# A change to a kernel

A Trainium2 kernel in raw Bass. Each change is traced through the code before it is run; then its result is given, and at the end why.

## The inputs

The reference program's inputs, by name, type and shape:

~~~text
x: float32 [2, 256, 512]
ctx_1024: float32 [2, 512, 128]
mask_SxS2_ff0: float32 [256, 512]
L0_attn_q_weight: float32 [512, 512]
L0_attn_q_scale: float32 [512]
L0_attn_k_weight: float32 [128, 512]
L0_attn_k_scale: float32 [128]
L0_attn_v_weight: float32 [128, 512]
L0_attn_v_scale: float32 [128]
L0_attn_o_weight: float32 [512, 512]
L0_attn_o_scale: float32 [512]
L0_ffn_qweight: int32 [8, 512, 16]
L0_ffn_lut4: float32 [512, 16]
L0_ffn_lut8: float32 [512, 256]
L0_ffn_bias: float32 [512]
~~~

## The kernel

This version passes the check below. Parts that the changes do not touch are left out, as marked.

~~~python
from contextlib import ExitStack
import concourse.bass as bass
from concourse import mybir
F32 = mybir.dt.float32
BF16 = mybir.dt.bfloat16
I32 = mybir.dt.int32
ALU = mybir.AluOpType
ACT = mybir.ActivationFunctionType
AX = mybir.AxisListType
P = 128
B, S, D = 2, 256, 512
T2 = 512
H, G, HD = 32, 8, 16
R = H // G
N = B * S
NT = N // P
DT = D // P
QT = S // P
KV = G * HD
VW = 32
Q_PART = (0, 0, 1, 1, 0, 2)
K_PART = (0, 1, 0, 1, 2, 0)
SLOTS = len(Q_PART)
KR = SLOTS * HD
EPS = 1e-5
LOWEST = -3.4e38
LUT = 16
PLANES = 4
# ... lines 29 to 38 stand in the diff
    return u // G % B
def group(u):
    return u % G
def key_tiles(u):
    return (T2 if layer(u) else S) // P
def first_chunk(u):
    return sum(key_tiles(v) for v in range(u))
def fills(u):
# ... lines 47 to 84 stand in the diff
        def sem(name):
            return stack.enter_context(nc.semaphore(name))
        ident = sb("ident", [P, P])
        ones = sb("ones", [P, P])
        xT = sb("xT", [P, DT, N])
        wqT = sb("wqT", [P, DT, D])
        wkvT = sb("wkvT", [P, DT, 2 * KV])
        woT = sb("woT", [P, DT, D])
        x = sb("x", [P, NT, D])
        O = sb("O", [P, NT, D])
        QA = sb("QA", [P, H, N], BF16)
        KA1 = sb("KA1", [P, G, N], BF16)
        KA2 = sb("KA2", [P, G, B * T2], BF16)
        V1 = sb("V1", [P, NT, G, VW])
        V2 = sb("V2", [P, B * T2 // P, G, VW])
        SM = sb("SM", [P, SM_RING, R * QT, T2])
        PTs = sb("PTs", [P, PT_RING, R * S])
        maskq = sb("maskq", [P, QT, T2])
        mx = sb("mx", [P, SM_RING, R * QT])
        rsum = sb("rsum", [P, QT, R, 1])
# ... lines 105 to 115 stand in the diff
        parts = sb("parts", [P, 3, DT, P], BF16)
        tmp = sb("tmp", [P, D])
        stats = sb("stats", [P, 6])
# ... lines 119 to 132 stand in the diff
        c_parts = O[:].rearrange("p a d -> p (a d)").bitcast(BF16)[:, 0:3 * B * T2].rearrange("p (s n) -> p s n", s=3)
        bits = QA[:].rearrange("p h n -> p (h n)").bitcast(I32).rearrange(
            "p (o c w b) -> p o c w b", o=DT, c=PLANES, w=WORDS)
        OT = wkvT[:, 0, :]
# ... lines 137 to 148 stand in the diff
        dq2 = nc.dram_tensor("dq2", (NT, 3, D, P), BF16, kind="Internal").ap()
        ld_planes = sem("ld_planes")
# ... lines 151 to 157 stand in the diff
        ld_mask = sem("ld_mask")
        ld_lut = sem("ld_lut")
        const_ready = sem("const_ready")
        pool_own = sem("pool_own")
        dve_own = sem("dve_own")
# ... lines 163 to 172 stand in the diff
        c_split = sem("c_split")
        v2_ready = sem("v2_ready")
        dq_written = sem("dq_written")
        dk_written = sem("dk_written")
        dc_written = sem("dc_written")
        qa_ready = sem("qa_ready")
# ... lines 179 to 182 left out
        sub_done = sem("sub_done")
        t_full = sem("t_full")
        exp_done = sem("exp_done")
        pv_done = sem("pv_done")
# ... lines 187 to 193 stand in the diff
        parts_sent = sem("parts_sent")
        qa2_ready = sem("qa2_ready")
        w_ready = sem("w_ready")
        wT_ready = sem("wT_ready")
        y_ready = sem("y_ready")
        y_sent = sem("y_sent")
        block = stack.enter_context(nc.Block())
        def dma_tile(eng, dst, src, s):
# ... lines 202 to 231 stand in the diff
            sp.wait_ge(dc_written, 48)
            for s in range(SLOTS):
                dma_tile(sp, KA2[s * HD:(s + 1) * HD, :, :], dk2[K_PART[s]].rearrange("(g d) n -> d g n", d=HD), ka2_ready)
            for t in range(NT):
                sp.wait_ge(x1_split, t + 1)
                for s in range(3):
                    dma_tile(sp, dq2[t, s].rearrange("(o p) n -> p o n", p=P), parts[:, s], parts_sent)
                sp.wait_ge(parts_sent, 48 * (t + 1))
                sp.wait_ge(a_full, first_fill(G * (t // QT + 1)))
# ... lines 241 to 243 left out
            for t in range(NT):
                sp.wait_ge(y_ready, t + 1)
                dma_tile(sp, out[t * P:(t + 1) * P, :], O[:, t, :], y_sent)
            sp.wait_ge(y_sent, 16 * NT)
        @block.gpsimd
        def _(pool):
            own = [0]
            def link(ins):
                own[0] += 1
                ins.then_inc(pool_own, 1)
                pool.wait_ge(pool_own, own[0])
            nc.gpsimd.memset(ones[:], 1.0)
            link(nc.gpsimd.memset(ident[:], 0.0))
            nc.gpsimd.affine_select(out=ident[:], in_=ident[:], compare_op=ALU.not_equal, fill=1.0, base=0,
                                    pattern=[[-1, P]], channel_multiplier=1).then_inc(const_ready, 1)
            link(nc.gpsimd.memset(V1[:], 0.0))
            nc.gpsimd.memset(V1[:, :, :, HD:HD + 1], 1.0).then_inc(const_ready, 1)
            pool.wait_ge(ld_ctx, 32)
# ... lines 262 to 264 left out
            nc.gpsimd.tensor_tensor(c_parts[:, 2], cT, c_parts[:, 1], ALU.subtract).then_inc(c_split, 1)
            pool.wait_ge(dk_written, 48)
            link(nc.gpsimd.memset(V2[:], 0.0))
            link(nc.gpsimd.memset(V2[:, :, :, HD:HD + 1], 1.0))
            nc.gpsimd.tensor_copy(V2[:, :, :, 0:HD], cN.rearrange("p (t g d) -> p t g d", g=G, d=HD)).then_inc(v2_ready, 1)
            def shift(u):
                keys = key_tiles(u) * P
                for i in range(R * QT):
                    pool.wait_ge(sm_ready, R * QT * u + i + 1)
                    row = SM[:, u % SM_RING, i, 0:keys]
# ... lines 275 to 280 stand in the diff
            def link(ins):
# ... lines 282 to 344 stand in the diff
            own = [0]
            def link(ins):
                own[0] += 1
                ins.then_inc(dve_own, 1)
                dve.wait_ge(dve_own, own[0])
            vec = nc.vector
            dve.wait_ge(ld_planes, 16)
            for i in range(BITS):
                ins = vec.tensor_scalar(bits[:, :, :, :, i].rearrange("p o c w -> p (o c w)"),
                                        planes[:].rearrange("p o c w -> p (o c w)"), i, 1,
                                        ALU.logical_shift_right, ALU.bitwise_and)
            link(ins)
            plane = [bits[:, :, c].rearrange("p o w b -> p o (w b)") for c in range(PLANES)]
            vec.scalar_tensor_tensor(out=code[:, 0], in0=plane[1], scalar=2.0, in1=plane[0], op0=ALU.mult, op1=ALU.add)
# ... lines 359 to 372 stand in the diff
                link(vec.tensor_copy(dst[1], src))
# ... lines 374 to 404 stand in the diff
                        entry = lut[:, o, j:j + 1]
                        if j == 0:
                            ins = vec.tensor_scalar(w_low[:, o], code[:, 0, o], entry, None, ALU.mult)
                        else:
                            ins = vec.scalar_tensor_tensor(out=w_low[:, o], in0=code[:, j % 2, o], scalar=entry,
                                                           in1=w_low[:, o], op0=ALU.mult, op1=ALU.add)
                        if j == LUT - 1:
                            ins.then_inc(w_ready, 1)
                            yield
                        else:
                            yield link(ins) if o == DT - 1 else ins
            def maxima(u, i):
# ... lines 417 to 423 stand in the diff
                else:
                    for q in range(QT):
# ... lines 426 to 435 stand in the diff
                for q in range(QT):
                    ins = vec.tensor_tensor(
                        O[:, t + q, group(u) * R * HD:(group(u) + 1) * R * HD].rearrange("p (r d) -> p r d", r=R),
# ... lines 439 to 482 stand in the diff
                for i in range(fills(u)):
                    maxima(u, i)
            for u in range(UNITS):
                ahead = fills(u + 2) if u + 2 < UNITS else 0
# ... lines 487 to 528 stand in the diff
                if i == 0:
                    if layer(u):
                        pe.wait_ge(ka2_ready, 16 * SLOTS)
# ... lines 532 to 538 stand in the diff
                    pe.wait_ge(q_out, 1)
                else:
                    pe.wait_ge(v_out, NT)
                if layer(u):
                    h, q = g * R + i // QT, i % QT
                    tok = b * S + q * P
                    last = mm(PA[:, f % 2, :], QA[0:KR, h, tok:tok + P], KA2[0:KR, g, b * T2:(b + 1) * T2], start=True, stop=True)
                else:
                    for q in range(QT):
                        tok = b * S + q * P
                        last = mm(PA[:, f % 2, q * S:(q + 1) * S], QA[0:KR, g * R + i, tok:tok + P],
                                  KA1[0:KR, g, b * S:(b + 1) * S], start=True, stop=True)
                last.then_inc(a_full, 1)
            def scored(f):
                n = first_fill(B * G)
# ... lines 554 to 574 stand in the diff
                if u == B * G and k == 0:
                    pe.wait_ge(v2_ready, 1)
                for r in range(R):
                    last = mm(PO[VW * r:VW * (r + 1), 0:S], V[:, batch(u) * key_tiles(u) + k, group(u), :],
# ... lines 579 to 633 stand in the diff
            for u in range(UNITS):
                ahead = fills(u + 2) if u + 2 < UNITS else 0
                for k in range(key_tiles(u)):
                    turn(u, k)
                    for i in range(k * ahead // key_tiles(u), (k + 1) * ahead // key_tiles(u)):
                        scores(u + 2, i)
                    if k >= 1:
# ... lines 641 to 653 stand in the diff
    import numpy as np
    import concourse.bacc as bacc
    from concourse.bass_utils import run_bass_kernel_spmd
    a = {k: np.asarray(v) for k, v in inputs.items()}
    x = a["x"].reshape(N, D)
    wk, wv = a["L0_attn_k_weight"], a["L0_attn_v_weight"]
# ... lines 660 to 669 stand in the diff
    nc = bacc.Bacc("TRN2", target_bir_lowering=False, num_devices=1)
    arrays, args = {}, []
    for name, v in lay.items():
        v = np.ascontiguousarray(v)
        arrays[f"in_{name}"] = v
        args.append(nc.dram_tensor(f"in_{name}", v.shape, mybir.dt.from_np(v.dtype), kind="ExternalInput").ap())
    out = nc.dram_tensor("out_0", (N, D), F32, kind="ExternalOutput").ap()
    kernel_body(nc, *args, out)
    r = run_bass_kernel_spmd(nc, [arrays], core_ids=[0])
    return r.results[0]["out_0"].reshape(B, S, D)
~~~

## The check

Each version is built for the chip and then run in the instruction-level simulator with its race detector on. The run must end, and the outputs must be finite and agree with the reference within bounds. A version can fail by a data race, a semaphore race, a deadlock, NaN or inf, wrong values, a read of memory that it has not written, or a refusal by the build. The simulator fills memory that was never written with NaN and refuses most reads of bytes that still belong to an earlier tile. The race detector takes semaphore waits and drains, with what follows from them, as order. Queue order serves between TensorE's matmuls and transposes, except in the row-tile case below; on another engine it does not order a compute instruction's write after an earlier compute instruction's read, whatever the distance. It also counts as data races, when nothing orders them, two engines on one PSUM bank and 32-partition quadrant, reads included; two matmuls from different row tiles of one tiling mode into one bank and quadrant; and two Pool instructions in which different Q7 cores both read or both write the same 16 partitions, the cores being counted from each operand's start partition. A wait on an engine's compute instruction covers its earlier compute instructions. Most reads of SBUF or PSUM bytes last written under another tensor's name are refused, padding included.

## Change 1, to the kernel above

~~~diff
--- before.py
+++ after.py
@@ -29,10 +29,13 @@
 BITS = 32
 WORDS = D // BITS
 NORM2 = 64.0 * 64.0
+STEPS = (2, 2)
 LUT_STEPS = (1, 1)
 UNITS = 2 * B * G
 SM_RING = 3
 PT_RING = 3
+T_RING = 3
+Q_SENDS = ((0, 0, 1), (0, 1, 2), (0, 2, 4), (1, 0, 4))
 def layer(u):
     return u // (B * G)
 def batch(u):
@@ -47,38 +50,25 @@
     return R * QT if layer(u) else R
 def first_fill(u):
     return sum(fills(v) for v in range(u))
-def kernel_body(nc, x_tok, x_T, wq_T, wq, wkv_T, wkv, wo_T, wo, scales_in,
+def kernel_body(nc, x_tok, x_T, wq_T, wkv_T, wo_T, scales_in, v_scale, o_scale,
                 ctx, ctx_T, mask, qweight, lut4, lut8, bias, out):
-    SIDE = {(u, k): [] for u in range(UNITS) for k in range(key_tiles(u))}
-    SIDE[(UNITS, 0)] = []
+    SIDE = {c: [] for c in range(first_chunk(UNITS) + 1)}
     for b in range(B):
         for n, t in enumerate(range(b * QT, (b + 1) * QT)):
-            at = G * (b + 1) + 1
-            k = n * key_tiles(at) // QT
-            SIDE[(at, k)].append(("turn_o", t))
-            SIDE[(at + 1, k)].append(("project_o", t))
-            SIDE[(at + 2, k)].append(("turn_x1", t))
-            SIDE[(at + 3, k)].append(("split_x1", t))
-            at = B * G + G * (b + 1) + 1
-            if b < B - 1:
-                SIDE[(at, k)].append(("norm_x2", t))
-                SIDE[(at + 1, 2 * n)].append(("turn_x2", t))
-                SIDE[(at + 2, 2 * n)].append(("ffn", t))
+            at = first_chunk(G * (b + 1) + 1)
+            SIDE[at + 2 * n].append(("turn_o", t))
+            SIDE[at + 2 * n + 1].append(("project_o", t))
+            SIDE[at + 2 * QT + n].append(("turn_x1", t))
+            at = first_chunk(B * G + G * (b + 1) + 1) if b < B - 1 else first_chunk(UNITS)
+            late = b < B - 1
+            SIDE[at].append(("norm_x2", t))
+            SIDE[at + (4 + n) * late].append(("turn_x2", t))
+            SIDE[at + (6 + n) * late].append(("ffn", t))
+    SIDE[first_chunk(UNITS)].sort(key=lambda s: ("norm_x2", "turn_x2", "ffn").index(s[0]))
     for o in range(DT):
-        SIDE[(3 * G + 1, o)].append(("turn_w", o))
-    last = range((B - 1) * QT, B * QT)
-    SIDE[(UNITS, 0)] = [(what, t) for what in ("norm_x2", "turn_x2", "ffn") for t in last]
-    NOT_PM = ("norm_x2", "split_x1")
-    uses = []
-    for u in range(UNITS):
-        for k in range(key_tiles(u)):
-            uses += [s for s in SIDE[(u, k)] if s[0] not in NOT_PM]
-        if u >= 1:
-            uses.append(("turn_unit", u - 1))
-    uses.append(("turn_unit", UNITS - 1))
-    uses += [s for s in SIDE[(UNITS, 0)] if s[0] not in NOT_PM]
-    PM_USE = {k: n for n, k in enumerate(uses)}
-    assert len(PM_USE) == len(uses)
+        SIDE[first_chunk(3 * G + 1) + o].append(("turn_w", o))
+    order = [s for c in sorted(SIDE) for s in SIDE[c] if s[0] != "norm_x2"]
+    PS_USE = {what: n for n, what in enumerate(order)}
     with ExitStack() as stack:
         def sb(name, shape, dt=F32):
             return stack.enter_context(nc.sbuf_tensor(name, shape, dt))
@@ -105,11 +95,10 @@
         idx = sb("idx", [P, DT, D], BF16)
         code = sb("code", [P, 2, DT, D], BF16)
         lut = sb("lut", [P, DT, LUT])
+        vo_scales = maskq[:].rearrange("p q t -> p (q t)")[:, 0:KV + D]
         planes = sb("planes", [P, DT, PLANES, WORDS], I32)
-        scl = sb("scl", [P, 16])
-        mean = sb("mean", [P, 16])
-        sv = sb("sv", [P, KV])
-        so = sb("so", [P, D])
+        scl = sb("scl", [P, DT + 1])
+        wsum = sb("wsum", [P, DT + 1])
         biasb = sb("biasb", [P, D])
         oT = sb("oT", [P, DT, P])
         xq = sb("xq", [P, 2, DT, P])
@@ -119,14 +108,20 @@
         mv = sb("mv", [P, 2])
         var = sb("var", [P, 1])
         root = sb("root", [P, 4])
-        wq_n = SM[:, 0].rearrange("p a t -> p (a t)")[:, 0:DT * D].rearrange("p (o i) -> p o i", o=DT)
-        wkv_n = SM[:, 0].rearrange("p a t -> p (a t)")[:, DT * D:DT * D + 2 * D].rearrange("p (o i) -> p o i", o=2)
-        wo_n = SM[:, 1].rearrange("p a t -> p (a t)")[:, 0:DT * D].rearrange("p (o i) -> p o i", o=DT)
-        cT = SM[:, 1].rearrange("p a t -> p (a t)")[:, DT * D:DT * D + B * T2]
-        cN = SM[:, 1].rearrange("p a t -> p (a t)")[:, DT * D + B * T2:DT * D + 2 * B * T2]
-        qf = SM[:, 2].rearrange("p a t -> p (a t)")[:, 0:DT * N].rearrange("p (o n) -> p o n", o=DT)
-        kf = SM[:, 2].rearrange("p a t -> p (a t)")[:, DT * N:DT * N + N]
-        diag = SM[:, 2].rearrange("p a t -> p (a t)")[:, (DT + 1) * N:(DT + 1) * (N + P)].rearrange("p (o n) -> p o n", o=DT + 1)
+        def free(slot, start, size):
+            return SM[:, slot].rearrange("p a t -> p (a t)")[:, start:start + size]
+        wq_raw = free(0, 0, DT * D).rearrange("p (i o) -> p i o", i=DT)
+        wkv_raw = free(0, DT * D, DT * 2 * KV).rearrange("p (i o) -> p i o", i=DT)
+        abs_q = free(0, DT * (D + 2 * KV), D)
+        abs_kv = free(0, DT * (D + 2 * KV) + D, 2 * KV)
+        wo_raw = free(1, 0, DT * D).rearrange("p (i o) -> p i o", i=DT)
+        cT = free(1, DT * D, B * T2)
+        cN = free(1, DT * D + B * T2, B * T2)
+        qf = free(2, 0, DT * N).rearrange("p (o n) -> p o n", o=DT)
+        kf = free(2, DT * N, N)
+        abs_o = free(2, (DT + 1) * N, D)
+        sv = free(2, (DT + 2) * N, KV)
+        so = free(2, (DT + 3) * N, D)
         pt_flat = PTs[:].rearrange("p a t -> p (a t)").bitcast(BF16)
         q_parts = pt_flat[:, 0:3 * DT * N].rearrange("p (s o n) -> p s o n", s=3, o=DT)
         k_parts = V2[:].rearrange("p a g v -> p (a g v)").bitcast(BF16)[:, 0:3 * N].rearrange("p (s n) -> p s n", s=3)
@@ -137,12 +132,14 @@
         x2T = wkvT[:, 1:3, :].rearrange("p a (b n) -> p (a b) n", n=P)
         w_low = xT
         w_lowT = wqT
-        PT = stack.enter_context(nc.psum_tensor("PT", [P, 2, R * S], F32))
+        PT = stack.enter_context(nc.psum_tensor("PT", [P, T_RING, 512], F32))
         PA = stack.enter_context(nc.psum_tensor("PA", [P, 2, 512], F32))
         PO = stack.enter_context(nc.psum_tensor("PO", [P, 512], F32))
         PM = stack.enter_context(nc.psum_tensor("PM", [P, 512], F32))
-        def q_psum(o):
-            return PT[:, o // 2, (o % 2) * N:(o % 2 + 1) * N]
+        PS = stack.enter_context(nc.psum_tensor("PS", [P, 512], F32))
+        def q_psum(b, o):
+            bank = 2 * b + o // 2
+            return (PS[:] if bank == 3 else PT[:, bank, :])[:, (o % 2) * S:(o % 2 + 1) * S]
         dq1 = nc.dram_tensor("dq1", (3, D, N), BF16, kind="Internal").ap()
         dk1 = nc.dram_tensor("dk1", (3, KV, N), BF16, kind="Internal").ap()
         dk2 = nc.dram_tensor("dk2", (3, KV, B * T2), BF16, kind="Internal").ap()
@@ -151,7 +148,7 @@
         ld_x = sem("ld_x")
         ld_wq = sem("ld_wq")
         ld_wkv = sem("ld_wkv")
-        ld_nat = sem("ld_nat")
+        ld_scales = sem("ld_scales")
         ld_wo = sem("ld_wo")
         ld_xn = sem("ld_xn")
         ld_ctx = sem("ld_ctx")
@@ -163,10 +160,11 @@
         act_own = sem("act_own")
         bits_done = sem("bits_done")
         signs = sem("signs")
+        abs_ready = sem("abs_ready")
+        sums_ready = sem("sums_ready")
         scales = sem("scales")
+        wo_scaled = sem("wo_scaled")
         q_ready = sem("q_ready")
-        sv_ready = sem("sv_ready")
-        sv_done = sem("sv_done")
         q_out = sem("q_out")
         v_out = sem("v_out")
         q_split = sem("q_split")
@@ -187,7 +185,8 @@
         po_free = sem("po_free")
         pm_full = sem("pm_full")
         pm_free = sem("pm_free")
-        o_ready = sem("o_ready")
+        ps_full = sem("ps_full")
+        ps_free = sem("ps_free")
         x1_ready = sem("x1_ready")
         x2_ready = sem("x2_ready")
         x1_split = sem("x1_split")
@@ -202,30 +201,33 @@
             eng.dma_start(dst, src).then_inc(s, 16)
         @block.sync
         def _(sp):
-            dma_tile(sp, planes[:], qweight[:, :, 0:PLANES, :], ld_planes)
+            dma_tile(sp, wkv_raw, wkv_T.rearrange("(t p) n -> p t n", p=P), ld_wkv)
             dma_tile(sp, xT[:], x_T.rearrange("(t p) n -> p t n", p=P), ld_x)
-            dma_tile(sp, wqT[:], wq_T.rearrange("(t p) n -> p t n", p=P), ld_wq)
-            dma_tile(sp, wkvT[:], wkv_T.rearrange("(t p) n -> p t n", p=P), ld_wkv)
-            dma_tile(sp, x[:], x_tok.rearrange("(t p) d -> p t d", p=P), ld_xn)
-            dma_tile(sp, woT[:], wo_T.rearrange("(t p) n -> p t n", p=P), ld_wo)
-            dma_tile(sp, maskq[:], mask.rearrange("(t p) k -> p t k", p=P), ld_mask)
+            dma_tile(sp, wq_raw, wq_T.rearrange("(t p) n -> p t n", p=P), ld_wq)
+            dma_tile(sp, cT, ctx_T, ld_ctx)
+            dma_tile(sp, cN.rearrange("p (t d) -> p t d", d=KV), ctx.rearrange("(t p) d -> p t d", p=P), ld_ctx)
+            dma_tile(sp, wo_raw, wo_T.rearrange("(t p) n -> p t n", p=P), ld_wo)
             dma_tile(sp, lut[:], lut4, ld_lut)
+            dma_tile(sp, biasb[:], bias.rearrange("(a o) -> a o", a=1).broadcast_to([P, D]), ld_lut)
             sp.wait_ge(q_split, 1)
             for s in range(3):
                 dma_tile(sp, dk1[s], k_parts[:, s, :], dk_written)
             sp.wait_ge(dk_written, 48)
             for s in range(SLOTS):
                 dma_tile(sp, KA1[s * HD:(s + 1) * HD, :, :], dk1[K_PART[s]].rearrange("(g d) n -> d g n", d=HD), ka1_ready)
-            for b in range(B):
-                tok = slice(b * S, (b + 1) * S)
-                sp.wait_ge(q_split, 2 + b)
+            sp.wait_ge(bits_done, 1)
+            for n, (b, o0, o1) in enumerate(Q_SENDS):
+                tok, rows = slice(b * S, (b + 1) * S), slice(o0 * P, o1 * P)
+                sp.wait_ge(q_split, 2 + n)
                 for s in range(3):
-                    dma_tile(sp, dq1[s, :, tok].rearrange("(o p) n -> p o n", p=P), q_parts[:, s, :, tok], dq_written)
-                sp.wait_ge(dq_written, 48 * (b + 1))
-                if b == 0:
-                    sp.wait_ge(bits_done, 1)
+                    dma_tile(sp, dq1[s, rows, tok].rearrange("(o p) n -> p o n", p=P), q_parts[:, s, o0:o1, tok], dq_written)
+                sp.wait_ge(dq_written, 48 * (n + 1))
                 for s in range(SLOTS):
-                    dma_tile(sp, QA[s * HD:(s + 1) * HD, :, tok], dq1[Q_PART[s], :, tok].rearrange("(h d) n -> d h n", d=HD), qa_ready)
+                    dma_tile(sp, QA[s * HD:(s + 1) * HD, o0 * P // HD:o1 * P // HD, tok],
+                             dq1[Q_PART[s], rows, tok].rearrange("(h d) n -> d h n", d=HD), qa_ready)
+            sp.wait_ge(scales, 4)
+            dma_tile(sp, maskq[:], mask.rearrange("(t p) k -> p t k", p=P), ld_mask)
+            dma_tile(sp, x[:], x_tok.rearrange("(t p) d -> p t d", p=P), ld_xn)
             sp.wait_ge(c_split, 1)
             for s in range(3):
                 dma_tile(sp, dk2[s], c_parts[:, s, :], dc_written)
@@ -275,6 +277,11 @@
                     nc.gpsimd.tensor_scalar(row, row, -1.0, mx[:, u % SM_RING, i:i + 1], ALU.mult, ALU.add).then_inc(sub_done, 1)
             for u in range(UNITS):
                 shift(u)
+                if u == 0:
+                    pool.wait_ge(signs, 3)
+                    pool.wait_ge(scales, 4)
+                    for i in range(DT):
+                        nc.gpsimd.tensor_tensor(woT[:, i, :], woT[:, i, :], so, ALU.mult).then_inc(wo_scaled, 1)
         @block.scalar
         def _(act):
             own = [0]
@@ -282,63 +289,63 @@
                 own[0] += 1
                 ins.then_inc(act_own, 1)
                 act.wait_ge(act_own, own[0])
-            dma_tile(act, wq_n, wq.rearrange("(t p) i -> p t i", p=P), ld_nat)
-            dma_tile(act, wkv_n, wkv.rearrange("(t p) i -> p t i", p=P), ld_nat)
-            dma_tile(act, scl[:, 0:10], scales_in, ld_nat)
-            dma_tile(act, wo_n, wo.rearrange("(t p) i -> p t i", p=P), ld_nat)
-            dma_tile(act, cT, ctx_T, ld_ctx)
-            dma_tile(act, cN.rearrange("p (t d) -> p t d", d=KV), ctx.rearrange("(t p) d -> p t d", p=P), ld_ctx)
-            dma_tile(act, biasb[:], bias.rearrange("(a o) -> a o", a=1).broadcast_to([P, D]), ld_lut)
+            dma_tile(act, planes[:], qweight[:, :, 0:PLANES, :], ld_planes)
+            dma_tile(act, scl[:], scales_in, ld_scales)
+            dma_tile(act, vo_scales[:, 0:KV], v_scale.rearrange("(a o) -> a o", a=1).broadcast_to([P, KV]), ld_scales)
+            dma_tile(act, vo_scales[:, KV:KV + D], o_scale.rearrange("(a o) -> a o", a=1).broadcast_to([P, D]), ld_scales)
+            act.wait_ge(ld_wkv, 16)
+            nc.scalar.activation(wkvT[:], wkv_raw, ACT.Sign).then_inc(signs, 1)
             act.wait_ge(ld_wq, 16)
-            nc.scalar.activation(wqT[:], wqT[:], ACT.Sign).then_inc(signs, 1)
-            act.wait_ge(ld_wkv, 16)
-            nc.scalar.activation(wkvT[:], wkvT[:], ACT.Sign).then_inc(signs, 1)
+            nc.scalar.activation(wqT[:], wq_raw, ACT.Sign).then_inc(signs, 1)
             act.wait_ge(scales, 1)
             act.wait_ge(q_ready, 1)
-            nc.scalar.activation(kf, PA[:, 0, :], ACT.Copy, scale=scl[:, 4:5]).then_inc(q_out, 1)
-            for o in range(DT):
-                act.wait_ge(q_ready, 2 + o)
-                nc.scalar.activation(qf[:, o], q_psum(o), ACT.Copy, scale=scl[:, o:o + 1]).then_inc(q_out, 1)
+            nc.scalar.activation(kf, PA[:, 0, :], ACT.Copy, scale=wsum[:, 4:5]).then_inc(q_out, 1)
+            act.wait_ge(scales, 2)
+            for b in range(B):
+                for o in range(DT):
+                    act.wait_ge(q_ready, 2 + b * DT + o)
+                    nc.scalar.activation(qf[:, o, b * S:(b + 1) * S], q_psum(b, o), ACT.Copy,
+                                         scale=wsum[:, o:o + 1]).then_inc(q_out, 1)
             act.wait_ge(ld_wo, 16)
-            nc.scalar.activation(woT[:], woT[:], ACT.Sign).then_inc(signs, 1)
+            nc.scalar.activation(woT[:], wo_raw, ACT.Sign).then_inc(signs, 1)
             def exps(u, k):
                 c = first_chunk(u) + k
-                act.wait_ge(t_full, c + 1)
                 if c >= PT_RING:
                     act.wait_ge(pv_done, c - PT_RING + 1)
                 else:
-                    act.wait_ge(dq_written, 48 * B)
-                nc.scalar.activation(PTs[:, c % PT_RING, :], PT[:, c % 2, :], ACT.Exp, scale=-1.0).then_inc(exp_done, 1)
+                    act.wait_ge(dq_written, 48 * len(Q_SENDS))
+                for j in range(2):
+                    act.wait_ge(t_full, 2 * c + j + 1)
+                    nc.scalar.activation(PTs[:, c % PT_RING, j * 512:(j + 1) * 512], PT[:, (2 * c + j) % T_RING, :],
+                                         ACT.Exp, scale=-1.0).then_inc(exp_done, 1)
             def unload(u):
                 act.wait_ge(pv_done, first_chunk(u + 1))
                 if u >= 1:
-                    act.wait_ge(pm_full, PM_USE[("turn_unit", u - 1)] + 1)
+                    act.wait_ge(pm_full, u)
                 nc.scalar.activation(OT, PO[:, 0:S], ACT.Copy).then_inc(po_free, 1)
             def side(what, t):
-                if what == "turn_o":
-                    act.wait_ge(pm_full, PM_USE[(what, t)] + 1)
-                    nc.scalar.activation(oT2[t % 2], PM[:].rearrange("p (o n) -> p o n", o=DT), ACT.Copy).then_inc(pm_free, 1)
+                if what not in ("turn_o", "turn_x1", "turn_x2", "turn_w"):
+                    return
+                act.wait_ge(ps_full, PS_USE[(what, t)] + 1)
+                turned = PS[:].rearrange("p (o n) -> p o n", o=DT)
+                if what in ("turn_o", "turn_x2"):
+                    nc.scalar.activation(oT2[t % 2], turned, ACT.Copy).then_inc(ps_free, 1)
                 if what == "turn_x1":
-                    act.wait_ge(pm_full, PM_USE[(what, t)] + 1)
                     if t >= 2:
                         act.wait_ge(x1_split, t - 1)
-                    nc.scalar.activation(xq[:, t % 2], PM[:].rearrange("p (o n) -> p o n", o=DT), ACT.Copy, scale=0.25).then_inc(pm_free, 1)
-                if what == "turn_x2":
-                    act.wait_ge(pm_full, PM_USE[(what, t)] + 1)
-                    nc.scalar.activation(oT2[t % 2], PM[:].rearrange("p (o n) -> p o n", o=DT), ACT.Copy).then_inc(pm_free, 1)
+                    nc.scalar.activation(xq[:, t % 2], turned, ACT.Copy, scale=HD ** -0.5).then_inc(ps_free, 1)
                 if what == "turn_w":
-                    act.wait_ge(pm_full, PM_USE[(what, t)] + 1)
-                    nc.scalar.activation(w_lowT[:, :, t * P:(t + 1) * P], PM[:].rearrange("p (i n) -> p i n", i=DT), ACT.Copy).then_inc(pm_free, 1)
+                    nc.scalar.activation(w_lowT[:, :, t * P:(t + 1) * P], turned, ACT.Copy).then_inc(ps_free, 1)
             oT2 = (oT[:], x2T)
             for u in range(UNITS):
                 for k in range(key_tiles(u)):
                     exps(u, k)
                     if k == 0 and u >= 1:
                         unload(u - 1)
-                    for what, t in SIDE[(u, k)]:
+                    for what, t in SIDE[first_chunk(u) + k]:
                         side(what, t)
             unload(UNITS - 1)
-            for what, t in SIDE[(UNITS, 0)]:
+            for what, t in SIDE[first_chunk(UNITS)]:
                 side(what, t)
         @block.vector
         def _(dve):
@@ -359,14 +366,18 @@
             link(vec.scalar_tensor_tensor(out=code[:, 1], in0=plane[3], scalar=2.0, in1=plane[2], op0=ALU.mult, op1=ALU.add))
             vec.scalar_tensor_tensor(out=idx[:], in0=code[:, 1], scalar=4.0, in1=code[:, 0], op0=ALU.mult,
                                      op1=ALU.add).then_inc(bits_done, 1)
-            dve.wait_ge(ld_nat, 16 * 4)
-            vec.tensor_reduce(mean[:, 0:4], wq_n, AX.X, ALU.add, apply_absolute_value=True)
-            link(vec.tensor_reduce(mean[:, 4:6], wkv_n, AX.X, ALU.add, apply_absolute_value=True))
-            link(vec.tensor_scalar(mean[:, 0:6], mean[:, 0:6], 1.0 / D, 1e-8, ALU.mult, ALU.max))
-            link(vec.tensor_tensor(scl[:, 0:6], scl[:, 0:6], mean[:, 0:6], ALU.mult))
-            vec.tensor_scalar(scl[:, 0:4], scl[:, 0:4], HD ** -0.5, None, ALU.mult).then_inc(scales, 1)
-            dve.wait_ge(const_ready, 1)
-            vec.tensor_scalar(diag[:, DT, :], ident[:], scl[:, 5:6], None, ALU.mult).then_inc(scales, 1)
+            for n, (raw, total, landed) in enumerate(((wkv_raw, abs_kv, ld_wkv), (wq_raw, abs_q, ld_wq))):
+                dve.wait_ge(landed, 16)
+                vec.tensor_reduce(total, raw.rearrange("p i o -> p o i"), AX.X, ALU.add,
+                                  apply_absolute_value=True).then_inc(abs_ready, 1)
+            def scale(total, given, extra, out_):
+                link(vec.tensor_scalar(out_, total, 1.0 / D, 1e-8, ALU.mult, ALU.max))
+                return vec.scalar_tensor_tensor(out=out_, in0=out_, scalar=extra, in1=given, op0=ALU.mult, op1=ALU.mult)
+            dve.wait_ge(ld_scales, 16 * 3)
+            dve.wait_ge(sums_ready, 1)
+            scale(PM[:, DT:DT + 1], scl[:, 4:5], 1.0, wsum[:, 4:5]).then_inc(scales, 1)
+            dve.wait_ge(sums_ready, 2)
+            scale(PM[:, 0:DT], scl[:, 0:4], HD ** -0.5, wsum[:, 0:4]).then_inc(scales, 1)
             def split(src, dst, done):
                 link(vec.tensor_copy(dst[0], src))
                 link(vec.tensor_tensor(src, src, dst[0], ALU.subtract))
@@ -374,31 +385,26 @@
                 vec.tensor_tensor(dst[2], src, dst[1], ALU.subtract).then_inc(done, 1)
             dve.wait_ge(q_out, 1)
             split(kf, [k_parts[:, s] for s in range(3)], q_split)
-            dve.wait_ge(q_out, 1 + DT)
-            for b in range(B):
+            for b, o0, o1 in Q_SENDS:
+                dve.wait_ge(q_out, 1 + b * DT + o1)
                 tok = slice(b * S, (b + 1) * S)
-                split(qf[:, :, tok], [q_parts[:, s, :, tok] for s in range(3)], q_split)
-            dve.wait_ge(sv_ready, 1)
-            vec.tensor_copy(sv[:], PM[:, 0:KV]).then_inc(sv_done, 1)
-            dve.wait_ge(sv_done, 1)
+                split(qf[:, o0:o1, tok], [q_parts[:, s, o0:o1, tok] for s in range(3)], q_split)
+            link(scale(PM[:, P:P + KV], vo_scales[:, 0:KV], 1.0, sv))
             dve.wait_ge(const_ready, 2)
-            dve.wait_ge(q_ready, 2 + DT)
+            dve.wait_ge(q_ready, 2 + B * DT)
             for t in range(NT):
                 vec.tensor_tensor(V1[:, t, :, 0:HD], PA[:, 1, t * KV:(t + 1) * KV].rearrange("p (g d) -> p g d", g=G),
-                                  sv[:].rearrange("p (g d) -> p g d", g=G), ALU.mult).then_inc(v_out, 1)
-            link(vec.tensor_reduce(mean[:, 6:10], wo_n, AX.X, ALU.add, apply_absolute_value=True))
-            link(vec.tensor_scalar(mean[:, 6:10], mean[:, 6:10], 1.0 / D, 1e-8, ALU.mult, ALU.max))
-            link(vec.tensor_tensor(scl[:, 6:10], scl[:, 6:10], mean[:, 6:10], ALU.mult))
-            for o in range(DT):
-                ins = vec.tensor_scalar(diag[:, o, :], ident[:], scl[:, 6 + o:7 + o], None, ALU.mult)
-            ins.then_inc(scales, 1)
-            dve.wait_ge(sv_ready, 2)
-            vec.tensor_copy(so[:], PO[:]).then_inc(sv_done, 1)
+                                  sv.rearrange("p (g d) -> p g d", g=G), ALU.mult).then_inc(v_out, 1)
+            dve.wait_ge(ld_wo, 16)
+            vec.tensor_reduce(abs_o, wo_raw.rearrange("p i o -> p o i"), AX.X, ALU.add,
+                              apply_absolute_value=True).then_inc(abs_ready, 1)
+            dve.wait_ge(sums_ready, 3)
+            scale(PO[:], vo_scales[:, KV:KV + D], 1.0, so).then_inc(scales, 2)
             dve.wait_ge(c_split, 1)
             dve.wait_ge(v2_ready, 1)
             def weights():
                 dve.wait_ge(ld_lut, 32)
-                dve.wait_ge(q_ready, 2 + DT)
+                dve.wait_ge(q_ready, 2 + B * DT)
                 for j in range(LUT):
                     yield link(vec.tensor_scalar(code[:, j % 2], idx[:], float(j), None, ALU.is_equal))
                     for o in range(DT):
@@ -417,7 +423,7 @@
                 f = first_fill(u) + i
                 dve.wait_ge(a_full, f + 1)
                 if u >= SM_RING:
-                    dve.wait_ge(t_full, first_chunk(u - SM_RING + 1))
+                    dve.wait_ge(t_full, 2 * first_chunk(u - SM_RING + 1))
                 if layer(u):
                     vec.tensor_tensor_reduce(SM[:, u % SM_RING, i, :], PA[:, f % 2, :], maskq[:, i % QT, :], 1.0, LOWEST,
                                              ALU.add, ALU.max, mx[:, u % SM_RING, i:i + 1]).then_inc(sm_ready, 1)
@@ -426,10 +432,9 @@
                         vec.tensor_scalar(SM[:, u % SM_RING, QT * i + q, 0:S], PA[:, f % 2, q * S:(q + 1) * S], 1.0, None,
                                           ALU.mult, ALU.max, accum_out=mx[:, u % SM_RING, QT * i + q:QT * i + q + 1]).then_inc(sm_ready, 1)
             def normalise(u):
-                n = PM_USE[("turn_unit", u)]
                 if u == 0:
                     dve.wait_ge(dc_written, 48)
-                dve.wait_ge(pm_full, n + 1)
+                dve.wait_ge(pm_full, u + 1)
                 pm = PM[:, 0:QT * P].rearrange("p (q r v) -> p q r v", q=QT, r=R)
                 link(vec.reciprocal(rsum[:], pm[:, :, :, HD:HD + 1]))
                 t = batch(u) * QT
@@ -439,44 +444,58 @@
                         pm[:, q, :, 0:HD], rsum[:, q].broadcast_to([P, R, HD]), ALU.mult)
                 ins.then_inc(pm_free, 1)
             def layernorm(src, dst, ready, t):
-                link(vec.bn_stats(stats[:], src))
+                yield link(vec.bn_stats(stats[:], src))
                 link(vec.bn_aggr(mv[:], stats[:]))
                 link(vec.tensor_scalar(var[:], mv[:, 1:2], EPS, None, ALU.add))
                 link(vec.tensor_scalar(root[:, 3:4].bitcast(I32), var[:].bitcast(I32), 1, None, ALU.logical_shift_right))
-                link(vec.tensor_scalar(root[:, 0:1].bitcast(I32), root[:, 3:4].bitcast(I32), -1.0, float(0x5F3759DF),
-                                       ALU.mult, ALU.add))
+                yield link(vec.tensor_scalar(root[:, 0:1].bitcast(I32), root[:, 3:4].bitcast(I32), -1.0, float(0x5F3759DF),
+                                             ALU.mult, ALU.add))
                 for _ in range(3):
                     link(vec.scalar_tensor_tensor(out=root[:, 1:2], in0=root[:, 0:1], scalar=var[:], in1=root[:, 0:1],
                                                   op0=ALU.mult, op1=ALU.mult))
                     link(vec.tensor_scalar(root[:, 2:3], root[:, 1:2], -0.5, 1.5, ALU.mult, ALU.add))
                     link(vec.tensor_tensor(root[:, 0:1], root[:, 0:1], root[:, 2:3], ALU.mult))
+                yield
                 vec.tensor_scalar(dst, src, mv[:, 0:1], root[:, 0:1], ALU.subtract, ALU.mult).then_inc(ready, 1)
                 dve.wait_ge(ready, t + 1)
+                yield
             def side(what, t):
                 if what == "project_o":
-                    dve.wait_ge(pm_full, PM_USE[(what, t)] + 1)
-                    vec.tensor_tensor(tmp[:], PM[:], so[:], ALU.mult).then_inc(pm_free, 1)
-                    dve.wait_ge(pm_free, PM_USE[(what, t)] + 1)
-                    link(vec.tensor_tensor(tmp[:], tmp[:], x[:, t], ALU.add))
-                    layernorm(tmp[:], x[:, t], x1_ready, t)
-                if what == "split_x1":
-                    dve.wait_ge(pm_free, PM_USE[("turn_x1", t)] + 1)
+                    dve.wait_ge(ps_full, PS_USE[(what, t)] + 1)
+                    vec.tensor_tensor(tmp[:], PS[:], x[:, t], ALU.add).then_inc(ps_free, 1)
+                    dve.wait_ge(ps_free, PS_USE[(what, t)] + 1)
+                    yield
+                    yield from layernorm(tmp[:], x[:, t], x1_ready, t)
+                if what == "turn_x1":
+                    dve.wait_ge(ps_free, PS_USE[(what, t)] + 1)
                     if t > 0:
                         dve.wait_ge(parts_sent, 48 * t)
-                    split(xq[:, t % 2], [parts[:, s] for s in range(3)], x1_split)
+                    src = xq[:, t % 2]
+                    link(vec.tensor_copy(parts[:, 0], src))
+                    yield link(vec.tensor_tensor(src, src, parts[:, 0], ALU.subtract))
+                    link(vec.tensor_copy(parts[:, 1], src))
+                    yield vec.tensor_tensor(parts[:, 2], src, parts[:, 1], ALU.subtract).then_inc(x1_split, 1)
                 if what == "norm_x2":
-                    last_unit = B * G + (t // QT + 1) * G - 1
-                    dve.wait_ge(pm_free, PM_USE[("turn_unit", last_unit)] + 1)
-                    link(vec.tensor_tensor(tmp[:], O[:, t], x[:, t], ALU.add))
-                    layernorm(tmp[:], x[:, t], x2_ready, t)
+                    dve.wait_ge(pm_free, B * G + (t // QT + 1) * G)
+                    yield link(vec.tensor_tensor(tmp[:], O[:, t], x[:, t], ALU.add))
+                    yield from layernorm(tmp[:], x[:, t], x2_ready, t)
                 if what == "ffn":
                     dve.wait_ge(x2_ready, t + 1)
-                    link(vec.tensor_tensor(tmp[:], x[:, t], biasb[:], ALU.add))
-                    dve.wait_ge(pm_full, PM_USE[(what, t)] + 1)
-                    vec.tensor_tensor(tmp[:], tmp[:], PM[:], ALU.add).then_inc(pm_free, 1)
-                    dve.wait_ge(pm_free, PM_USE[(what, t)] + 1)
-                    layernorm(tmp[:], O[:, t], y_ready, t)
+                    yield link(vec.tensor_tensor(tmp[:], x[:, t], biasb[:], ALU.add))
+                    dve.wait_ge(ps_full, PS_USE[(what, t)] + 1)
+                    vec.tensor_tensor(tmp[:], tmp[:], PS[:], ALU.add).then_inc(ps_free, 1)
+                    dve.wait_ge(ps_free, PS_USE[(what, t)] + 1)
+                    yield
+                    yield from layernorm(tmp[:], O[:, t], y_ready, t)
+            def between():
+                for c in sorted(SIDE):
+                    for what, t in SIDE[c]:
+                        while now[0] < c:
+                            yield "early"
+                        yield from side(what, t)
             work = weights()
+            now = [-1]
+            rest = between()
             dve.wait_ge(ld_xn, 16)
             dve.wait_ge(ld_mask, 16)
             for u in (0, 1):
@@ -487,42 +506,56 @@
                 for k in range(key_tiles(u)):
                     for i in range(k * ahead // key_tiles(u), (k + 1) * ahead // key_tiles(u)):
                         maxima(u + 2, i)
-                    for _ in range(LUT_STEPS[layer(u)]):
+                    now[0] = first_chunk(u) + k
+                    if u == 3 * G and k == 0:
+                        for _ in work:
+                            pass
+                    steps = STEPS[layer(u)]
+                    while steps and next(rest, "early") != "early":
+                        steps -= 1
+                    for _ in range(min(steps, LUT_STEPS[layer(u)])):
                         next(work, None)
-                    for what, t in SIDE[(u, k)]:
-                        if what == "turn_w" and t == 0:
-                            for _ in work:
-                                pass
-                        side(what, t)
                 if u >= 1:
                     normalise(u - 1)
             normalise(UNITS - 1)
-            for what, t in SIDE[(UNITS, 0)]:
-                side(what, t)
+            now[0] = first_chunk(UNITS)
+            for _ in rest:
+                pass
         @block.tensor
         def _(pe):
             mm = nc.tensor.matmul
+            def sums(cols, total, n, ready):
+                pe.wait_ge(abs_ready, ready)
+                if n == 1:
+                    last = mm(cols, total, ones[:, 0:1], start=True, stop=True)
+                else:
+                    last = mm(cols, ones[:], total, start=True, stop=True)
+                return last
+            pe.wait_ge(const_ready, 1)
+            sums(PM[:, DT:DT + 1], abs_kv[:, 0:KV], 1, 1)
+            sums(PM[:, P:P + KV], abs_kv[:, KV:2 * KV], KV, 1).then_inc(sums_ready, 1)
             pe.wait_ge(ld_x, 16)
-            pe.wait_ge(signs, 2)
+            pe.wait_ge(signs, 1)
             for i in range(DT):
                 last = mm(PA[:, 0, :], wkvT[:, i, 0:KV], xT[:, i, :], start=(i == 0), stop=(i == DT - 1))
             last.then_inc(q_ready, 1)
+            pe.wait_ge(scales, 1)
             for o in range(DT):
-                for i in range(DT):
-                    last = mm(q_psum(o), wqT[:, i, o * P:(o + 1) * P], xT[:, i, :], start=(i == 0), stop=(i == DT - 1))
-                last.then_inc(q_ready, 1)
+                last = sums(PM[:, o:o + 1], abs_q[:, o * P:(o + 1) * P], 1, 2)
+            last.then_inc(sums_ready, 1)
+            pe.wait_ge(signs, 2)
+            for b in range(B):
+                for o in range(DT):
+                    for i in range(DT):
+                        last = mm(q_psum(b, o), wqT[:, i, o * P:(o + 1) * P], xT[:, i, b * S:(b + 1) * S],
+                                  start=(i == 0), stop=(i == DT - 1))
+                    last.then_inc(q_ready, 1)
             for t in range(NT):
                 for i in range(DT):
                     last = mm(PA[:, 1, t * KV:(t + 1) * KV], xT[:, i, t * P:(t + 1) * P], wkvT[:, i, KV:2 * KV],
                               start=(i == 0), stop=(i == DT - 1))
             last.then_inc(q_ready, 1)
-            pe.wait_ge(scales, 2)
-            pe.wait_ge(const_ready, 1)
-            mm(PM[:, 0:KV], ones[:], diag[:, DT, :], start=True, stop=True).then_inc(sv_ready, 1)
-            pe.wait_ge(scales, 3)
-            for o in range(DT):
-                last = mm(PO[:, o * P:(o + 1) * P], ones[:], diag[:, o, :], start=True, stop=True)
-            last.then_inc(sv_ready, 1)
+            sums(PO[:], abs_o, D, 3).then_inc(sums_ready, 1)
             def scores(u, i):
                 f = first_fill(u) + i
                 b, g = batch(u), group(u)
@@ -532,7 +565,8 @@
                         pe.wait_ge(qa2_ready, 16 * SLOTS * QT * (b + 1))
                     else:
                         pe.wait_ge(ka1_ready, 16 * SLOTS)
-                        pe.wait_ge(qa_ready, 16 * SLOTS * (b + 1))
+                        sends = [n for n, (sb_, o0, o1) in enumerate(Q_SENDS) if sb_ == b and o0 <= g * R * HD // P < o1]
+                        pe.wait_ge(qa_ready, 16 * SLOTS * (sends[0] + 1))
                 if f >= 2:
                     pe.wait_ge(sm_ready, scored(f - 2))
                 elif f == 0:
@@ -554,21 +588,23 @@
                 return QT * (f + 1) if f < n else QT * n + f + 1 - n
             def turn(u, k):
                 c = first_chunk(u) + k
-                if c < 2:
-                    pe.wait_ge(q_out, 1 + DT)
-                else:
-                    pe.wait_ge(exp_done, c - 1)
-                for i in range(R * QT):
-                    if k == 0:
-                        pe.wait_ge(sub_done, R * QT * u + i + 1)
-                    last = nc.tensor.transpose(PT[:, c % 2, i * P:(i + 1) * P],
-                                               SM[:, u % SM_RING, i, k * P:(k + 1) * P], ident[:])
-                last.then_inc(t_full, 1)
+                for j in range(2):
+                    n = 2 * c + j
+                    if n < T_RING:
+                        pe.wait_ge(q_out, 1 + B * DT)
+                    else:
+                        pe.wait_ge(exp_done, n - T_RING + 1)
+                    for i in range(4 * j, 4 * j + 4):
+                        if k == 0:
+                            pe.wait_ge(sub_done, R * QT * u + i + 1)
+                        last = nc.tensor.transpose(PT[:, n % T_RING, (i % 4) * P:(i % 4 + 1) * P],
+                                                   SM[:, u % SM_RING, i, k * P:(k + 1) * P], ident[:])
+                    last.then_inc(t_full, 1)
             def product(u, k):
                 c = first_chunk(u) + k
-                pe.wait_ge(exp_done, c + 1)
+                pe.wait_ge(exp_done, 2 * c + 2)
                 if k == 0 and u == 0:
-                    pe.wait_ge(sv_done, 2)
+                    pe.wait_ge(scales, 4)
                 if k == 0 and u >= 1:
                     pe.wait_ge(po_free, u)
                 V = V2 if layer(u) else V1
@@ -579,55 +615,48 @@
                               PTs[:, c % PT_RING, r * S:(r + 1) * S], start=(k == 0), stop=(k == key_tiles(u) - 1),
                               tile_position=(0, VW * r))
                 last.then_inc(pv_done, 1)
-            def pm_claim(n):
+            def ps_claim(n):
                 if n == 0:
-                    pe.wait_ge(sv_done, 1)
+                    pe.wait_ge(q_out, 1 + B * DT)
                 else:
-                    pe.wait_ge(pm_free, n)
+                    pe.wait_ge(ps_free, n)
             def turn_unit(u):
                 pe.wait_ge(po_free, u + 1)
-                pm_claim(PM_USE[("turn_unit", u)])
+                if u == 0:
+                    pe.wait_ge(scales, 4)
+                else:
+                    pe.wait_ge(pm_free, u)
                 for q in range(QT):
                     last = nc.tensor.transpose(PM[:, q * P:(q + 1) * P], OT[:, q * P:(q + 1) * P], ident[:])
                 last.then_inc(pm_full, 1)
             def side(what, t):
-                if what in NOT_PM:
+                if what == "norm_x2":
                     return
-                n = PM_USE[(what, t)]
+                n = PS_USE[(what, t)]
                 tile = oT if t % 2 == 0 else x2T
                 if what == "turn_o":
-                    u = (t // QT + 1) * G - 1
-                    pe.wait_ge(pm_free, PM_USE[("turn_unit", u)] + 1)
-                    pm_claim(n)
-                    for i in range(DT):
-                        last = nc.tensor.transpose(PM[:, i * P:(i + 1) * P], O[:, t, i * P:(i + 1) * P], ident[:])
-                if what == "project_o":
-                    pe.wait_ge(signs, 3)
-                    pe.wait_ge(pm_free, PM_USE[("turn_o", t)] + 1)
-                    pm_claim(n)
-                    for i in range(DT):
-                        last = mm(PM[:], tile[:, i, :], woT[:, i, :], start=(i == 0), stop=(i == DT - 1))
+                    pe.wait_ge(pm_free, (t // QT + 1) * G)
                 if what == "turn_x1":
                     pe.wait_ge(x1_ready, t + 1)
-                    pm_claim(n)
-                    for i in range(DT):
-                        last = nc.tensor.transpose(PM[:, i * P:(i + 1) * P], x[:, t, i * P:(i + 1) * P], ident[:])
                 if what == "turn_x2":
                     pe.wait_ge(x2_ready, t + 1)
-                    pm_claim(n)
-                    for i in range(DT):
-                        last = nc.tensor.transpose(PM[:, i * P:(i + 1) * P], x[:, t, i * P:(i + 1) * P], ident[:])
                 if what == "turn_w":
                     pe.wait_ge(w_ready, t + 1)
-                    pm_claim(n)
+                ps_claim(n)
+                if what == "project_o":
+                    pe.wait_ge(wo_scaled, DT)
+                    pe.wait_ge(ps_free, PS_USE[("turn_o", t)] + 1)
                     for i in range(DT):
-                        last = nc.tensor.transpose(PM[:, i * P:(i + 1) * P], w_low[:, t, i * P:(i + 1) * P], ident[:])
-                if what == "ffn":
-                    pe.wait_ge(pm_free, max(PM_USE[("turn_x2", t)], PM_USE[("turn_w", DT - 1)]) + 1)
-                    pm_claim(n)
+                        last = mm(PS[:], tile[:, i, :], woT[:, i, :], start=(i == 0), stop=(i == DT - 1))
+                elif what == "ffn":
+                    pe.wait_ge(ps_free, max(PS_USE[("turn_x2", t)], PS_USE[("turn_w", DT - 1)]) + 1)
                     for i in range(DT):
-                        last = mm(PM[:], tile[:, i, :], w_lowT[:, i, :], start=(i == 0), stop=(i == DT - 1))
-                last.then_inc(pm_full, 1)
+                        last = mm(PS[:], tile[:, i, :], w_lowT[:, i, :], start=(i == 0), stop=(i == DT - 1))
+                else:
+                    src = {"turn_o": O, "turn_x1": x, "turn_x2": x, "turn_w": w_low}[what]
+                    for i in range(DT):
+                        last = nc.tensor.transpose(PS[:, i * P:(i + 1) * P], src[:, t, i * P:(i + 1) * P], ident[:])
+                last.then_inc(ps_full, 1)
             for u in (0, 1):
                 for i in range(fills(u)):
                     scores(u, i)
@@ -641,13 +670,13 @@
                         product(u, k - 1)
                     elif u >= 1:
                         product(u - 1, key_tiles(u - 1) - 1)
-                    for what, t in SIDE[(u, k)]:
+                    for what, t in SIDE[first_chunk(u) + k]:
                         side(what, t)
                 if u >= 1:
                     turn_unit(u - 1)
             product(UNITS - 1, key_tiles(UNITS - 1) - 1)
             turn_unit(UNITS - 1)
-            for what, t in SIDE[(UNITS, 0)]:
+            for what, t in SIDE[first_chunk(UNITS)]:
                 side(what, t)
 _OUT = ((B, S, D), "float32")
 def kernel(**inputs):
@@ -660,10 +689,10 @@
     wkv = np.concatenate([wk, wv], axis=0)
     ctx = a["ctx_1024"].reshape(B * T2, KV)
     lay = {
-        "x_tok": x, "x_T": x.T, "wq_T": a["L0_attn_q_weight"].T, "wq": a["L0_attn_q_weight"],
-        "wkv_T": wkv.T, "wkv": wkv, "wo_T": a["L0_attn_o_weight"].T, "wo": a["L0_attn_o_weight"],
-        "scales": np.concatenate([a[f"L0_attn_{n}_scale"].reshape(-1, P).T for n in "qkvo"], axis=1),
-        "ctx": ctx, "ctx_T": ctx.T, "mask": a["mask_SxS2_ff0"],
+        "x_tok": x, "x_T": x.T, "wq_T": a["L0_attn_q_weight"].T, "wkv_T": wkv.T, "wo_T": a["L0_attn_o_weight"].T,
+        "scales": np.concatenate([a[f"L0_attn_{n}_scale"].reshape(-1, P).T for n in "qk"], axis=1),
+        "v_scale": a["L0_attn_v_scale"], "o_scale": a["L0_attn_o_scale"],
+                "ctx": ctx, "ctx_T": ctx.T, "mask": a["mask_SxS2_ff0"],
         "qweight": a["L0_ffn_qweight"].reshape(8, DT, P, WORDS).transpose(2, 1, 0, 3),
         "lut4": a["L0_ffn_lut4"].reshape(DT, P, LUT).transpose(1, 0, 2), "lut8": a["L0_ffn_lut8"], "bias": a["L0_ffn_bias"],
     }
~~~

### Trace

1. Hunks in order.
   - Constants: `STEPS`, `T_RING = 3`, `Q_SENDS` added.
   - `kernel_body`: signature changed; `SIDE` is now indexed by chunk, and `PS_USE` replaces `PM_USE`.
   - SBUF: `vo_scales` lies over `maskq`; `wsum` is added; `mean`, `sv`, `so` are removed as tensors.
   - Ring views in `SM`: `wq_raw`, `wkv_raw`, `abs_q`, `abs_kv` in slot 0; `wo_raw` in slot 1; `abs_o`, `sv`, `so` in slot 2.
   - PSUM: `PT` becomes three banks and `PS` is new; `q_psum(b, o)` packs halves of 256 columns.
   - Semaphores: `ld_scales`, `abs_ready`, `sums_ready`, `wo_scaled`, `ps_full`, `ps_free` come; `ld_nat`, `sv_ready`, `sv_done`, `o_ready` go.
   - sync: loads reordered, Q sent in four pieces, mask and x loaded after `scales` 4.
   - Pool: scales `woT` by `so` after `shift(0)`.
   - scalar: Sign from the raw views; `qf` copied in eight pieces; exps in halves.
   - vector: strided absolute sums, `scale`, sliced side work as generators.
   - tensor: `sums`, Q matmuls per (b, o), `turn` in halves, side work in `PS`.
   - Host: inputs changed.

2. Space. PSUM: `PT` 3 banks, `PA` 2, `PO` 1, `PM` 1, `PS` 1, which makes 8. It fits exactly. An `SM` slot holds R*QT*T2 = 4*2*512 = 4096 elements. Slot 0: `wq_raw` 0–2048, `wkv_raw` 2048–3072, `abs_q` 3072–3584, `abs_kv` 3584–3840. Slot 1: `wo_raw` 0–2048, `cT` to 3072, `cN` to 4096. Slot 2: `qf` 0–2048, `kf` to 2560, `abs_o` to 3072, `sv` 3072–3200, `so` 3584–4096. Nothing overlaps inside a slot.

3. Startup for deadlock. `abs_kv` gives `abs_ready` 1; PE runs the K and V sums, so `sums_ready` is 1, and DVE sets `scales` 1. PE's next group waits for `scales` 1 and `abs_ready` 2; DVE issues the second reduce before it waits for `sums_ready`, so this proceeds. Then `sums_ready` 2, `scales` 2. The last `scale(PO[:], ...)` adds 2, so `scales` reaches 4. The mask load over `vo_scales` waits for `scales` 4, after both uses. DVE waits for `ld_mask` only after that. No cycle appears here.

4. Does PM stay apart between engines at startup? DVE reads `PM[:, DT:DT + 1]` for `scales` 1, and PE's `PM[:, o:o + 1]` sums come after `pe.wait_ge(scales, 1)`. The first `turn_unit` waits for `scales` 4, after the `sv` read. This closes.

5. Do the Q matmuls and the scalar copies share a bank? `bank = 2 * b + o // 2`, and the columns are `(o % 2) * S` onward. For b = 0: o = 0 is PT bank 0, columns 0–255; o = 1 is PT bank 0, columns 256–511. Both cover 128 partitions. Pairs (2, 3), and b = 1's two pairs, behave the same; the last pair is in `PS`.

6. PE's order: for (0, 0) four matmuls, then `last.then_inc(q_ready, 1)`, making `q_ready` 2. It goes on at once to (0, 1), with no wait in the loop. Scalar's first copy has `act.wait_ge(q_ready, 2 + b * DT + o)` = 2, then reads `q_psum(0, 0)`. So ScalarE may read bank 0, columns 0–255, while TensorE writes bank 0, columns 256–511. The Trainium skill's PSUM page says two engines on one bank and quadrant collide even at disjoint columns, and that the guard must be by bank and quadrant.

7. Could another wait hold the copy until (0, 1) is written? `act.wait_ge(scales, 2)` precedes the loop. `scales` 2 follows `sums_ready` 2, which PE raises before its Q matmuls. It says nothing of (0, 1). In the other direction, PE's Q matmuls wait for nothing that scalar does after `signs` 2, which precedes the copies. So the read of (0, 0) and the write of (0, 1) are unordered. In the old code `PT` was `[P, 2, R * S]` with `(o % 2) * N`, N = 512, so each o had a full bank; the per-o wait sufficed there. For the middle trip (0, 2) and (0, 3) in bank 1, and the last pair (1, 2) and (1, 3) in `PS`, the same gap stands. On timing, PE's next four matmuls start directly after the increment, so real overlap is likely too.

8. Slot 1 reuse. Sign now reads `wo_raw` instead of `woT` in place: `nc.scalar.activation(woT[:], wo_raw, ACT.Sign).then_inc(signs, 1)`. `maxima(1, i)` writes `SM[:, 1, QT * i + q, 0:S]`, over rows of `wo_raw`. DVE waits before it: `ld_wo`, `sums_ready` 3, `c_split`, `v2_ready`, `ld_xn`, `ld_mask`, `a_full`. PE's `sums(PO[:], abs_o, D, 3)` waits on DVE's reduce only. The scores waits shown name `ka1_ready`, `qa_ready`, `sm_ready`, `q_out`, `v_out`. The only `signs` 3 wait printed is Pool's, after `shift(0)`. `q_out` 9 comes from a copy before the Sign, so it does not cover it. The unprinted Pool lines before `c_split` cannot be judged, but no printed line orders this read before the overwrite.

9. Slot 2 reuse. Pool reads `so` in `tensor_tensor(woT[:, i, :], woT[:, i, :], so, ALU.mult)` after `shift(0)`. `so` is elements 3584–4095, which is row 7 of slot 2. `maxima(2, 3)` with q = 1 writes `SM[:, 2, 7, 0:S]`. It runs in unit 0 at k = 1, waiting for `a_full` 12; u = 2 is below `SM_RING`, so no `t_full` wait applies. PE's turn(0, 1) needs at most `sub_done` 8, raised before the four multiplies. `wo_scaled` is waited for only by `project_o`, much later. A second write-after-read with no order, now between Pool and DVE.

10. Does slot 0 have the same gap? `maxima(0)` overwrites `wq_raw` and `abs_q`. DVE waited for `q_ready` 2 + 8 = 10, raised after PE waited for `signs` 2; PE's reads of the sums precede `sums_ready` 2. DVE's own reduces are ordered through `abs_ready` and PE. This slot closes.

11. The halved turns. c = 0: n = 0, 1 use PT banks 0, 1; c = 1: n = 2 uses bank 2, n = 3 waits for `exp_done` 1 and uses bank 0. `exps` waits for `t_full` 2c + j + 1 for each half; `product` waits for `exp_done` 2c + 2. Since each half owns a bank, this ring is sound. `normalise` counts `pm_full` u + 1 and PE's `turn_unit` waits for `pm_free` u, consistent with PM holding unit turns alone.

12. Weighing. Three unordered pairs were found. The earliest in the run is step 6: ScalarE reading one half of a PT bank while TensorE writes the other half; no wait exists in either direction. Next are the `wo_raw` overwrite and the `so` overwrite. All are the same kind, and the allocation and semaphore counts examined give no earlier stop. The expected failure is a data race, reported at the Q projection's bank sharing.

Verdict before the run: it fails with a data race (chance of passing: 4 in 100).

### Result

The version failed with a data race.

~~~text
PsumBankConflict: PSUM bank conflict (core 0): Activation READ(PT) and the earlier PE WRITE(PT) both use PSUM bank 0, partitions 0-31, and nothing orders them: the earlier instruction is PE instruction #18 and engine Activation is only synchronized with PE instructions through #14.
Prior Instruction I-2859 :  PE Matmult out=[dt.float32@PT_set+256:[[1536, 128], [1, 256]]] in=[dt.float32@xT_set+1536:[[2048, 128], [1, 256]], dt.float32@wqT_set+1664:[[2048, 128], [1, 128]]] start_tensor_calc=False stop_tensor_calc=True tile_size=(128, 128) tile_position=(0, 0)  update:S[q_ready]++1
Current Instruction I-745 : ACT Activation wait:S[q_ready]>=2 out=[dt.float32@SM_set+8192:[[12288, 128], [1, 256]]] in=[dt.float32@PT_set:[[1536, 128], [1, 256]], 0, dt.float32@wsum_set:[[5, 128], [1, 1]], 0] func=ActivationFunctionType.Copy  update:S[q_out]++1
~~~

## Trying a fix

Step 6 found it: q_ready>=2 covers PE only through #14, while #18 writes PT+256 in bank 0, whose other half Activation reads. The copy must await its bank's pair. Steps 8 and 9 name two further gaps: DVE must await signs 3 and wo_scaled DT.

~~~diff
--- before.py
+++ after.py
@@ -304,5 +304,5 @@
             for b in range(B):
                 for o in range(DT):
-                    act.wait_ge(q_ready, 2 + b * DT + o)
+                    act.wait_ge(q_ready, 3 + b * DT + o // 2 * 2)
                     nc.scalar.activation(qf[:, o, b * S:(b + 1) * S], q_psum(b, o), ACT.Copy,
                                          scale=wsum[:, o:o + 1]).then_inc(q_out, 1)
@@ -425,4 +425,6 @@
                 if u >= SM_RING:
                     dve.wait_ge(t_full, 2 * first_chunk(u - SM_RING + 1))
+                if u == SM_RING - 1 and i == R - 1:
+                    dve.wait_ge(wo_scaled, DT)
                 if layer(u):
                     vec.tensor_tensor_reduce(SM[:, u % SM_RING, i, :], PA[:, f % 2, :], maskq[:, i % QT, :], 1.0, LOWEST,
@@ -499,4 +501,5 @@
             dve.wait_ge(ld_xn, 16)
             dve.wait_ge(ld_mask, 16)
+            dve.wait_ge(signs, 3)
             for u in (0, 1):
                 for i in range(fills(u)):
~~~

The pair waits become 3, 5, 7 and 9, so each copy follows both writers of its bank, and PE waits for none of those copies. The Sign needs no maxima, and Pool's multiplies need only unit 0's, issued before `maxima(2, 3)`, so neither new DVE wait should deadlock. The main risk is another reuse of a ring slot, or a fault in a left-out line, that the first message hid. Chance of passing: 80 in 100.

The patched version passed the check.

The run confirms the three waits together; it proves no hunk alone, and the patched version was not run on a chip. The patch cures the fault. It gives up overlap of a pair's first copy with its second output's matmuls; `signs` 3 could be awaited just before `maxima(1, 0)`. The forecast's "PE waits for none of those copies" is false: `turn` waits for `q_out` 9, though only after all the Q matmuls.

## Why change 1 failed

In the earlier kernel `(o % 2) * N` with N = 512 gave each output a whole bank, so a wait for that output alone sufficed.

The deciding rule is in the check and in the Trainium skill's PSUM page: order by bank and quadrant, not by address. That page measures TensorE writes against ScalarE reads at disjoint columns as `PSUM_COLLISION`, usually with wrong data, so a run on a chip would go wrong where the two overlap in time.

The trace in hindsight. Steps 5 and 6 decided it, and they hold. The overwrites in steps 8 and 9 were not run to a report, since the bank conflict came first. The one in step 9 rests on printed waits alone; the one in step 8 is likely, as the Pool lines left out before `c_split` could not be judged. The patched version closes both: `dve.wait_ge(signs, 3)` puts the Sign's read of `wo_raw` before any `maxima`, and the wait for `wo_scaled` at `DT` puts Pool's four reads of `so` before `maxima(2, 3)` writes row 7 of that slot.

To carry over. When a change packs two matmul outputs into one PSUM bank, check that each read by another engine is ordered, one way or the other, against every write to that bank and quadrant, not just against the writes to its own columns. When it parks operands in a ring slot, check every read of them against the first later write to the same bytes.
